# A change to a kernel

A Trainium2 kernel in raw Bass. Each change is traced through the code before it is run; then its result is given, and at the end why.

## The kernel

This version passes the check below. Parts that the changes do not touch are left out, as marked.

~~~python
import concourse.bass as bass
from concourse import mybir
from contextlib import ExitStack
def vit_tower_kernel(nc, x, cls_tok, tok_w, tok_b, w_q, b_q, w_k, b_k, w_v, b_v, w_o, b_o,
                     gate_w, gate_b, w1, b1, w2, b2, out):
    fp32, bf16 = mybir.dt.float32, mybir.dt.bfloat16
    fp32r = mybir.dt.float32r
    i32, u32 = mybir.dt.int32, mybir.dt.uint32
    ALU = mybir.AluOpType
    ACT = mybir.ActivationFunctionType
    AX = mybir.AxisListType
    P = 128
    NI, C, IMG, _ = x.shape
    D, F_IN = tok_w.shape
    KER = 16
    STEP = IMG // KER
    T = STEP * STEP + 1
    H, _, DH = w_q.shape
    HD = H * DH
    E, _, F = w1.shape
    D1 = D - P
# ... lines 22 to 26 left out
    TT = G3 * T
    NT = -(-NI // G3)
    NIT = NT // 2
    NTOK = NI * T
    NPAD = NT * TT
    LAST = NTOK - (NT - 1) * TT
    HC = H // 2
    HB = 4
    NG = H // HB
    KH = F // P
    W2T = 2 * TT
    ROW = D + 2
    REGION = NTOK + P
# ... lines 40 to 44 left out
    assert NTILE % U == 0 and NT % 2 == 0 and ROWS_A * NI == P
# ... lines 46 to 50 left out
    queue = nc.dram_tensor("queue", [(E + 1) * REGION, ROW], fp32).ap()
    ctx = ExitStack()
    with ctx:
# ... lines 54 to 57 left out
        bank = [ctx.enter_context(nc.psum_tensor(f"bank{i}", [P, 512], fp32)) for i in range(8)]
        ident = sb("ident", [P, P])
# ... lines 60 to 65 left out
        idtab = sb("idtab", [P, NT])
# ... lines 67 to 72 left out
        assert 4 * NPAD <= 2 * E * F
        wo = sb("wo", [P, HC, D])
        gw0, gw1 = sb("gw0", [P, E]), sb("gw1", [D1 + 1, E])
# ... lines 76 to 83 left out
        w1bl = w1s[:, :].bitcast(fp32r)[0:D1 + 2, E * F:2 * E * F]
        assert XE + KF * D + 2 * D <= 2 * E * F
        WHI, WLO, WHH, WL1 = range(4)
        with nc.sbuf_tensor("wp", [P, 4, 3 * HD], fp32r) as wp:
            pass
        w2s = sb("w2s", [P, E, KH, D])
        assert 4 * 3 * HD <= E * KH * D
        b2s = sb("b2s", [P, E, D])
        slot0 = sb("slot0", [P, E])
        xq = [sb(f"xq{u}", [P, ROW]) for u in range(U)]
# ... lines 94 to 102 left out
        with ExitStack() as ca:
# ... lines 104 to 107 left out
            wraw0, wraw1 = sba("wraw0", [P, F_IN]), sba("wraw1", [D1, F_IN])
# ... lines 109 to 148 left out
            def _(sp):
# ... lines 150 to 165 left out
                for n, w in enumerate((w_q, w_k, w_v)):
# ... lines 167 to 169 left out
                    for r in range(2):
                        sp.dma_start(wraw[r * D1:(r + 1) * D1, 1, cols].rearrange("c (h e) -> c h e", h=H),
# ... lines 172 to 174 left out
                sp.dma_start(gw1[0:D1, :], gate_w[P:D, :]).then_inc(ld_small, 16)
                sp.dma_start(gw1[D1:D1 + 1, :], gate_b.rearrange("(a e) -> a e", a=1)).then_inc(ld_small, 16)
# ... lines 177 to 182 left out
                for g in range(GROUPS):
# ... lines 184 to 189 left out
                    if g == 1:
# ... lines 191 to 195 left out
                        sp.dma_start(wraw[D1:D1 + 2, 1, :], bqkv_split[:, :]).then_inc(bhl_in, 16)
# ... lines 197 to 203 left out
            def _(act):
# ... lines 205 to 207 left out
                for s in range(TILES_A + 3):
# ... lines 209 to 213 left out
                    if s == 2:
                        act.wait_ge(cls_full, 1)
                        act.wait_ge(const_pool, 5)
                        for part, rows, off in ((XHI, P, 0), (XH1, D1, P), (XHL, D1, P)):
                            last = nc.scalar.copy(xp[0:rows, part, 0:NTOK].rearrange("c (b t) -> c b t", t=T)[:, :, 0],
                                                  bank[7][0:rows, off:off + NI])
                        last.then_inc(xt_out, 1)
# ... lines 221 to 226 left out
                    if n >= 0:
                        g, pj = divmod(n, STEP)
                        act.wait_ge(lt_done, n + 1)
                        for part, rows, off in ((XHI, P, 0), (XH1, D1, P), (XHL, D1, P)):
                            last = nc.scalar.copy(columns(n, part, 0, rows),
                                                  bank[6 + n % 2][0:rows, off:off + P].rearrange("c (r b) -> c r b", r=ROWS_A))
                        last.then_inc(xt_out, 1)
                act.wait_ge(bhl_in, 16)
                nc.scalar.copy(wp[D1:D1 + 2, WL1, :], wraw[D1:D1 + 2, 1, :])
                act.wait_ge(w_acc0, 16)
            @block.gpsimd
            def _(pool):
                pool.memset(ident[:, :], 0.0).then_inc(pool_link, 1)
                pool.wait_ge(pool_link, 1)
                pool.affine_select(out=ident[:, :], in_=ident[:, :], compare_op=ALU.not_equal, fill=1.0,
# ... lines 242 to 245 left out
                pool.memset(xparts[0:D1, XH1, NTOK:NPAD], 0.0).then_inc(const_pool, 1)
                pool.wait_ge(const_pool, 4)
                pool.memset(xparts[D1:P, XH1, :], 1.0).then_inc(const_pool, 1)
# ... lines 249 to 284 left out
            def _(dve):
# ... lines 286 to 304 left out
                def low_tokens(n):
# ... lines 306 to 309 left out
                    nc.vector.tensor_tensor(columns(n, XHL, D1, P), src[0:D1, P:2 * P].rearrange("c (r b) -> c r b", r=ROWS_A),
                                            columns(n, XH1, 0, D1).bitcast(fp32), ALU.subtract).then_inc(xt_low, 1)
                for s in range(TILES_A + 4):
                    if s == 3:
# ... lines 314 to 316 left out
                        nc.vector.tensor_tensor(cls[D1:P, XHL, :], bank[7][0:D1, P:P + NI],
                                                cls[0:D1, XH1, :].bitcast(fp32), ALU.subtract).then_inc(xt_low, 1)
# ... lines 319 to 323 left out
                    if 0 <= m < 6:
                        dve.wait_ge(whi_done, m + 1)
                        cols = slice(m % 3 * HD, (m % 3 + 1) * HD)
                        rows = (P, D1)[m // 3]
                        nc.vector.tensor_tensor(wp[0:rows, (WLO, WL1)[m // 3], cols], wraw[0:rows, m // 3, cols],
                                                wp[0:rows, (WHI, WHH)[m // 3], cols].bitcast(fp32), ALU.subtract)
                    if s == 1:
# ... lines 331 to 337 left out
                        nc.vector.tensor_copy(identb[:, :], ident[0:TT, 0:TT])
                        nc.vector.tensor_copy(idtab[:, :], idtabi[:, :])
                        link(nc.vector.tensor_copy(iota8[:, :], iotai[:, :]))
                        nc.vector.tensor_scalar(slot0[:, :], iota8[:, :], float(REGION), None, ALU.mult).then_inc(const_dve, 1)
# ... lines 342 to 369 left out
            def _(pe):
                pe.wait_ge(const_pool, 1)
                pe.wait_ge(ld_tokw, 32)
                for k in range(KF):
                    nc.tensor.transpose(bank[k][:, 0:P], wraw0[:, k * P:(k + 1) * P], ident[:, :])
                    nc.tensor.transpose(bank[k][:, P:D], wraw1[:, k * P:(k + 1) * P], ident[0:D1, 0:D1]).then_inc(wt_full, 1)
                pe.wait_ge(wt_out, KF)
                for s in range(TILES_A + 3):
                    if s < TILES_A:
# ... lines 379 to 382 left out
                        for k in range(KF):
                            last = nc.tensor.transpose(bank[2 * (s % 2) + k // 4][:, (k % 4) * P:(k % 4 + 1) * P],
                                                       xc[s % 2][:, k * P:(k + 1) * P], ident[:, :])
                        last.then_inc(tr_done, 1)
                    if s == 2:
                        pe.wait_ge(cls_xn, 1)
                        nc.tensor.transpose(bank[7][:, 0:NI], clsn[:, 0:P], ident[0:NI, 0:NI])
                        nc.tensor.transpose(bank[7][0:D1, P:P + NI], clsn[:, P:D], ident[0:NI, 0:NI]).then_inc(cls_full, 1)
                    n = s - 1
                    if 0 <= n < TILES_A:
# ... lines 393 to 396 left out
                        for k in range(KF):
                            last = nc.tensor.matmul(bank[4 + n % 2][:, 0:D], pxt[n % 2][:, k, :], wtok[:, k, :],
                                                    start=(k == 0), stop=(k == KF - 1))
                        last.then_inc(emb_done, 1)
                    n = s - 3
                    if n >= 0:
# ... lines 403 to 405 left out
                        nc.tensor.transpose(bank[6 + n % 2][:, 0:P], xn[n % 2][:, 0:P], ident[:, :])
                        nc.tensor.transpose(bank[6 + n % 2][0:D1, P:2 * P], xn[n % 2][:, P:D], ident[:, :]).then_inc(lt_done, 1)
        PROJ_JOBS, ROT_JOBS, TAIL_JOBS = 5, 6, 6
        with ExitStack() as cb:
            def sbb(name, shape, dt=fp32):
                return cb.enter_context(nc.sbuf_tensor(name, shape, dt))
            def semb(name):
                return cb.enter_context(nc.semaphore(name))
# ... lines 414 to 420 left out
            zt = [sbb(f"zt{j}", [P, HC, TT]) for j in range(2)]
            hb = [sbb(f"hb{j}", [TT, D]) for j in range(2)]
            h2 = [sbb(f"h2{j}", [TT, D]) for j in range(2)]
            stb = [sbb(f"stb{j}", [TT, 6]) for j in range(2)]
# ... lines 425 to 431 stand in the diff
            mx8 = [sbb(f"mx8{j}", [TT, 8]) for j in range(2)]
            ix8 = [sbb(f"ix8{j}", [TT, 8], u32) for j in range(2)]
            ixf = [sbb(f"ixf{j}", [TT, 2]) for j in range(2)]
            msk = [sbb(f"msk{j}", [TT, 2, E]) for j in range(2)]
            mskb = [sbb(f"mskb{j}", [TT, E], bf16) for j in range(2)]
            dl = [sbb(f"dl{j}", [TT, 1]) for j in range(2)]
# ... lines 438 to 444 stand in the diff
            padid = sbb("padid", [P, 1], i32)
            cntf, cnti = sbb("cntf", [1, E]), sbb("cnti", [1, E], i32)
            tilef = sbb("tilef", [1, E])
            cum = [tilef] + [sbb(f"cum{n}", [1, E]) for n in range(1, 4)]
# ... lines 449 to 455 left out
            full = [semb(f"full{b}") for b in range(8)]
            free = [semb(f"free{b}") for b in range(8)]
            xs_ready, row1_done, p_done = semb("xs_ready"), semb("row1_done"), semb("p_done")
            even_done, scored, sub_done, exp_done = semb("even_done"), semb("scored"), semb("sub_done"), semb("exp_done")
# ... lines 460 to 467 stand in the diff
            att_link, tail_link, pool_linkb = semb("att_link"), semb("tail_link"), semb("pool_link_b")
            ld_b1, b1_ready, b1_w, b1_in = semb("ld_b1"), semb("b1_ready"), semb("b1_w"), semb("b1_in")
# ... lines 470 to 475 stand in the diff
            def head_of(g, n):
                return 2 * n + g if g < 2 else 2 * HB + n
            def turn(i, jobs, k):
                return i * jobs + k
            block = cb.enter_context(nc.Block())
            @block.sync
            def _(sp):
                def load_hb(i, j, rows=TT):
                    sp.wait_ge(h2_done, i * 2 + (j + 1))
                    sp.dma_start(hb[j][0:rows, :], resid_rows[bass.ds(i * W2T + j * TT, rows), :]).then_inc(hb_in[j], 16)
                def store_h2(i, j, rows=TT):
                    sp.wait_ge(h2_done, i * 2 + (j + 3))
                    sp.dma_start(acc[bass.ds(i * W2T + j * TT, rows), :], h2[j][0:rows, :]).then_inc(acc_w[j], 16)
                for j in range(2):
                    sp.sem_inc(acc_w[j], 1)
# ... lines 491 to 494 left out
                sp.dma_start(w1b[0:D1, :, :], w1[:, P:D, :].rearrange("e c f -> c e f")).then_inc(ld_w1, 16)
                sp.dma_start(w1b[D1:P, :, :], w1[:, P:D, :].rearrange("e c f -> c e f")).then_inc(ld_w1, 16)
# ... lines 497 to 499 left out
                with sp.Fori(0, NIT - 2) as i:
# ... lines 501 to 503 left out
                store_h2(NIT - 2, 0)
                load_hb(NIT - 1, 0)
                store_h2(NIT - 2, 1)
                load_hb(NIT - 1, 1, LAST)
                sp.wait_ge(b1_w, 32)
                sp.wait_ge(hib_done, E)
                sp.dma_start(w1b[D1:D1 + 2, :, :].rearrange("a e f -> a (e f)"), b1_split[:, :]).then_inc(b1_in, 16)
                store_h2(NIT - 1, 0)
                store_h2(NIT - 1, 1, LAST)
                sp.wait_ge(pads, 1)
                sp.dma_start(queue[E * REGION:E * REGION + P, :], padrow[:, :]).then_inc(pad_w, 16)
                sp.wait_ge(tables, 1)
                for e in range(E // 2):
                    row = sp.value_load(padtab[0:1, e:e + 1], min_val=e * REGION, max_val=e * REGION + NTOK)
                    sp.dma_start(queue[bass.ds(row, P), :], padrow[:, :]).then_inc(pad_w, 16)
# ... lines 519 to 526 stand in the diff
                for j in range(2):
                    sp.wait_ge(acc_w[j], 16 * NIT + 1)
            @block.gpsimd
            def _(pool):
                def copy_tokens(i):
                    nc.gpsimd.tensor_copy(xs[:, :, :], xp[:, :, bass.ds(i * W2T, W2T)]).then_inc(xs_ready, 1)
                def rstd(i, j):
                    pool.wait_ge(mvb_done, i * 2 + (j + 1))
                    settle(pool)
                    nc.gpsimd.tensor_scalar(veb[j][:, :], mvb[j][:, 1:2], EPS, None, ALU.add).then_inc(pool_linkb, 1)
                    pool.wait_ge(pool_linkb, i * 2 + (j + 1))
                    nc.gpsimd.tensor_tensor(rsb[j][:, :], veb[j][:, :], mhalf[0:TT, :], ALU.pow).then_inc(rsb_done, 1)
                def next_tokens(i):
# ... lines 540 to 604 stand in the diff
                    act.wait_ge(full[b], turn(i, jobs, k))
                    nc.scalar.copy(dst, src).then_inc(free[b], 1)
                def qk_out(i, n):
                    drain(i, n % 2, PROJ_JOBS, n // 2 + 1, qk[:, n, :, :].rearrange("p a t -> p (a t)"),
# ... lines 609 to 620 left out
                def x2_out(i, k, j):
                    act.wait_ge(full[7], turn(i, TAIL_JOBS, k))
                    nc.scalar.copy(x2t0[j][:, :], bank[7][:, 0:TT])
                    nc.scalar.copy(x2t1[j][0:D1, :], bank[7][0:D1, TT:2 * TT]).then_inc(free[7], 1)
                def gate_exp(i, j):
                    act.wait_ge(dl_done, i * 2 + (j + 1))
                    nc.scalar.activation(el[j][:, 0:1], dl[j][:, :], ACT.Exp).then_inc(el_done, 1)
# ... lines 628 to 631 left out
                def body(i, tail=True, fill=qk_out, then=lambda n: None):
                    if tail:
                        x2_out(i - 1, 1, 0)
                    probs(i, 0)
                    v_out(i, 0)
                    v_out(i, 1)
                    then(0)
                    pt_out(i, 5, 1, 0)
                    pt_out(i, 6, 1, 1)
                    fill(i + 1, 0)
                    pt_out(i, 5, 2, 2)
                    probs(i, 1)
                    zt_out(i, 6, 2, 0, 0, 4)
                    zt_out(i, 5, 3, 0, 4, 2)
                    if tail:
                        gate_exp(i - 1, 0)
                    fill(i + 1, 1)
                    fill(i + 1, 2)
                    if tail:
                        x2_out(i - 1, 3, 1)
                    fill(i + 1, 3)
                    fill(i + 1, 4)
                    pt_out(i, 6, 3, 0)
                    pt_out(i, 5, 4, 1)
                    if tail:
                        gate_exp(i - 1, 1)
                    fill(i + 1, 5)
                    pt_out(i, 6, 4, 2)
                    then(1)
                    zt_out(i, 6, 5, 1, 0, 4)
                    zt_out(i, 5, 6, 1, 4, 2)
                    then(2)
                for b in range(2):
                    act.sem_inc(free[b], 1)
                for n in range(HC):
                    qk_out(0, n)
                body(0, tail=False)
                with act.Fori(1, NIT - 1) as i:
                    body(i)
# ... lines 671 to 681 left out
                body(NIT - 1, fill=lambda i, n: high_b(n), then=then)
                x2_out(NIT - 1, 1, 0)
                high_a(5)
                high_a(6)
                x2_out(NIT - 1, 3, 1)
                gate_exp(NIT - 1, 0)
                high_a(7)
                gate_exp(NIT - 1, 1)
                act.wait_ge(pads, 1)
                act.wait_ge(tables, 1)
                for e in range(E // 2, E):
                    row = act.value_load(padtab[0:1, e:e + 1], min_val=e * REGION, max_val=e * REGION + NTOK)
                    act.dma_start(queue[bass.ds(row, P), :], padrow[:, :]).then_inc(pad_w2, 16)
                act.wait_ge(pad_w2, 16 * (E // 2))
            @block.vector
            def _(dve):
                ATT_LINKS, TAIL_LINKS = 6, 16
                count = {"att": 0, "tail": 0}
# ... lines 700 to 703 left out
                def link_tail(i, ins):
                    count["tail"] += 1
                    ins.then_inc(tail_link, 1)
                    dve.wait_ge(tail_link, i * TAIL_LINKS + count["tail"])
                def sub_max(i, j):
                    dve.wait_ge(scored, i * 2 + (j + 1))
                    for g in range(NG):
                        sv = bank[2 + g][0:TT, 0:HB * TT].rearrange("q (h k) -> q h k", h=HB)
                        last = nc.vector.reduce_max(mx[j][:, g * HB:(g + 1) * HB], sv, AX.X)
                    link_att(i, last)
                    for g in range(NG):
                        sv = bank[2 + g][0:TT, 0:HB * TT].rearrange("q (h k) -> q h k", h=HB)
                        mb = mx[j][:, g * HB:(g + 1) * HB].rearrange("q (h o) -> q h o", o=1).to_broadcast([TT, HB, TT])
                        last = nc.vector.tensor_tensor(pr[j][:, g * HB:(g + 1) * HB, :], sv, mb, ALU.subtract)
                    last.then_inc(sub_done, 1)
                def norm_probs(i, j):
                    dve.wait_ge(exp_done, i * 2 + (j + 1))
                    link_att(i, nc.vector.reduce_sum(rinv[j][:, :], pr[j][:, :, :], AX.X))
                    link_att(i, nc.vector.reciprocal(rinv[j][:, :], rinv[j][:, :]))
# ... lines 723 to 725 left out
                def o_out(i, b, k, j):
                    dve.wait_ge(full[b], turn(i, ROT_JOBS, k))
                    dve.wait_ge(hb_in[j], (i + 1) * 16)
                    dve.wait_ge(acc_w[j], i * 16 + 1)
                    nc.vector.tensor_tensor(h2[j][:, :], bank[b][0:TT, 0:D], hb[j][:, :], ALU.add).then_inc(free[b], 1)
                    dve.wait_ge(free[b], turn(i, ROT_JOBS, k + 1))
                    nc.vector.bn_stats(stb[j][:, :], h2[j][:, :]).then_inc(h2_done, 1)
# ... lines 733 to 743 stand in the diff
                    nc.vector.tensor_copy(lg[j][:, :], bank[7][0:TT, 0:E]).then_inc(free[7], 1)
                    dve.wait_ge(free[7], turn(i, TAIL_JOBS, k + 1))
                    settle(dve)
                    link_tail(i, nc.vector.max(mx8[j][:, :], lg[j][:, :]))
                    nc.vector.tensor_tensor(dl[j][:, :], mx8[j][:, 1:2], mx8[j][:, 0:1], ALU.subtract).then_inc(dl_done, 1)
                    link_tail(i, nc.vector.max_index(ix8[j][:, :], mx8[j][:, :], lg[j][:, :]))
                    link_tail(i, nc.vector.tensor_copy(ixf[j][:, :], ix8[j][:, 0:2]))
                    for n in range(2):
# ... lines 752 to 758 stand in the diff
                    for n in range(2):
                        last = nc.vector.tensor_tensor_reduce(out=s8[j][:, 1 + n, :], in0=msk[j][:, n, :], in1=s8[j][:, 0, :],
                                                              scale=1.0, scalar=0.0, op0=ALU.mult, op1=ALU.add,
# ... lines 762 to 773 stand in the diff
                    w = w1bl[0:D1, e * F:(e + 1) * F]
                    nc.vector.tensor_tensor(w, w1b[0:D1, e, :], w1bh[0:D1, e * F:(e + 1) * F].bitcast(fp32), ALU.subtract)
                def low_a(e):
                    dve.wait_ge(hia_done, e + 1)
                    w = w1al[:, e * F:(e + 1) * F]
                    nc.vector.tensor_tensor(w, w1a[:, e, :], w1ah[:, e * F:(e + 1) * F].bitcast(fp32), ALU.subtract)
                def low_parts(n0, n1):
                    for n in range(n0, n1):
                        if n < E:
# ... lines 783 to 792 stand in the diff
                    norm_probs(i, 0)
# ... lines 794 to 811 stand in the diff
                    assert count["att"] == ATT_LINKS
                def link(ins):
                    count["tables"] += 1
                    ins.then_inc(link_b, 1)
                    dve.wait_ge(link_b, count["tables"])
                def tables_out():
# ... lines 818 to 834 left out
                    link(nc.vector.scalar_tensor_tensor(rowf[:, :], et[:, :], float(REGION), rowf[:, :], ALU.mult, ALU.add))
# ... lines 836 to 838 left out
                for j in range(2):
                    nc.vector.memset(x2t1[j][D1:D1 + 1, :], 1.0).then_inc(row1_done, 1)
                count["tables"] = 0
                dve.sem_inc(sub_done, 1)
                dve.sem_inc(h2_done, 2)
                for b in (5, 6, 7):
                    dve.sem_inc(free[b], 1)
                dve.wait_ge(ld_b1, 16)
                link(nc.vector.tensor_copy(b1hl[:, 0, :].bitcast(fp32r), b1r[:, :]))
                nc.vector.tensor_tensor(b1hl[:, 1, :].bitcast(fp32r), b1r[:, :], b1hl[:, 0, :], ALU.subtract).then_inc(b1_ready, 1)
# ... lines 849 to 873 stand in the diff
            def _(pe):
                mm = nc.tensor.matmul
                def start(i, b, jobs, k):
                    pe.wait_ge(free[b], turn(i, jobs, k))
                def mm_parts(o, w, x, x_stationary):
                    steps = ((WHI, XHI, P), (WLO, XHI, P), (WHI, XLO, P), (WHH, XHL, P), (WL1, XH1, D1 + 2))
                    for n, (wn, xn_, rows) in enumerate(steps):
                        pair = (w(wn, rows), x(xn_, rows))
                        last = mm(o, *(pair[::-1] if x_stationary else pair), start=(n == 0), stop=(n == len(steps) - 1))
                    return last
                def qk_proj(i, c):
                    b, k = c % 2, c // 2 + 1
                    start(i, b, PROJ_JOBS, k)
                    for n in range(2):
                        o = bank[b][:, n * W2T:(n + 1) * W2T]
                        cols = slice(n * HD + c * P, n * HD + (c + 1) * P)
                        last = mm_parts(o, lambda part, rows: wp[0:rows, part, cols],
                                        lambda part, rows: xp[0:rows, part, bass.ds(i * W2T, W2T)], False)
                    last.then_inc(full[b], 1)
                def v_proj(i, j):
                    for b in range(2):
# ... lines 895 to 897 left out
                        mm_parts(o, lambda part, rows: wp[0:rows, part, cols],
                                 lambda part, rows: xs[0:rows, part, j * TT:(j + 1) * TT], True).then_inc(full[b], 1)
                def scores(i, j):
# ... lines 901 to 903 left out
                    def head(g, n):
                        h = head_of(g, n)
                        rows = slice(DH * (h % 2), DH * (h % 2 + 1))
                        q = qk[rows, h // 2, 0, j * TT:(j + 1) * TT]
                        k = qk[rows, h // 2, 1, j * TT:(j + 1) * TT]
# ... lines 909 to 917 left out
                    for n in range(HB):
                        last = head(1, n)
                    last.then_inc(scored, 1)
                def pt_job(i, b, k, j, g):
                    pe.wait_ge(p_done, i * 2 + (j + 1))
                    start(i, b, ROT_JOBS, k)
                    for n in range(HB):
                        last = nc.tensor.transpose(bank[b][0:TT, n * TT:(n + 1) * TT], pr[j][:, g * HB + n, :], ident[0:TT, 0:TT])
                    last.then_inc(full[b], 1)
                def pv_job(i, b, k, j, chunks, pt_turns):
# ... lines 928 to 930 left out
                    for m, c in enumerate(chunks):
                        for half in range(2):
                            h = 2 * c + half
                            g, n = (half, c) if h < 2 * HB else (2, h - 2 * HB)
                            last = mm(bank[b][DH * half:DH * (half + 1), m * TT:(m + 1) * TT], vs[j][:, h, :], pt[g][:, n, :],
                                      start=True, stop=True)
                    last.then_inc(full[b], 1)
                def o_job(i, b, k, j, zt_turns):
                    for zb, zk in zt_turns:
                        pe.wait_ge(free[zb], turn(i, ROT_JOBS, zk + 1))
                    start(i, b, ROT_JOBS, k)
# ... lines 942 to 952 stand in the diff
                    mm(bank[7][0:TT, 0:E], x2t1[j][:, :], gw1[:, :], start=False, stop=True).then_inc(full[7], 1)
                def rank_job(i, k, j, rows=TT):
                    pe.wait_ge(mask_done, i * 2 + (j + 1))
# ... lines 956 to 967 stand in the diff
                    if tail:
                        gate_job(i - 1, 2, 0)
                    scores(i, 1)
                    v_proj(i, 1)
                    pt_job(i, 5, 1, 0, 0)
                    pt_job(i, 6, 1, 0, 1)
                    if more:
# ... lines 975 to 977 left out
                    pe.wait_ge(free[1], turn(i, PROJ_JOBS, 5))
                    pv_job(i, 6, 2, 0, range(4), [(5, 1), (6, 1)])
                    pv_job(i, 5, 3, 0, range(4, HC), [(5, 2)])
                    if more:
# ... lines 982 to 988 stand in the diff
                        gate_job(i - 1, 4, 1)
                    if more:
                        qk_proj(i + 1, 4)
                    pt_job(i, 6, 3, 1, 0)
                    pt_job(i, 5, 4, 1, 1)
                    if tail:
                        rank_job(i - 1, 5, 0)
                    if more:
# ... lines 997 to 999 left out
                    if tail:
                        rank_job(i - 1, 6, 1)
                    pe.wait_ge(free[0], turn(i, PROJ_JOBS, 6))
                    pe.wait_ge(free[1], turn(i, PROJ_JOBS, 6))
                    pv_job(i, 6, 5, 1, range(4), [(6, 3), (5, 4)])
                    pv_job(i, 5, 6, 1, range(4, HC), [(6, 4)])
                pe.wait_ge(ld_small, 16 * 4)
# ... lines 1007 to 1021 stand in the diff
        with ExitStack() as cc:
            def sbc(name, shape, dt=fp32):
                return cc.enter_context(nc.sbuf_tensor(name, shape, dt))
            def semc(name):
                return cc.enter_context(nc.semaphore(name))
            idx = [sbc(f"idx{u}", [P, 1], u32) for u in range(U)]
# ... lines 1028 to 1030 left out
            xh1 = [sbc(f"xh1{u}", [D1 + 2, P], fp32r) for u in range(2)]
# ... lines 1032 to 1046 left out
            def _(sp):
                def load_rows(t, u):
                    row = sp.value_load(rowtab[0:1, bass.ds(t, 1)], min_val=0, max_val=E * REGION)
                    sp.dma_start(xq[u][:, :], queue[bass.ds(row, P), :]).then_inc(xq_in[u], 16)
                for u in range(1, U):
                    load_rows(u, u)
                with sp.Fori(0, NLOOP - 1) as i:
# ... lines 1054 to 1058 left out
            def _(pool):
                pool.sem_inc(added, U)
                with pool.Fori(0, NLOOP) as i:
                    for u in range(U):
                        pool.wait_ge(y_scaled, i * U + (u + 3))
                        pool.sem_inc(settled, 1)
                        nc.gpsimd.indirect_dma_start(
                            out=acc[:, :], out_offset=bass.IndirectOffsetOnAxis(idx[u][:, :], 0),
                            in_=yout[u][:, :], in_offset=None, bounds_check=NTOK + P - 1, oob_is_err=True,
                            compute_op=ALU.add).then_inc(sent[u], 16)
                        pool.wait_ge(sent[u], i * 16 + 16)
                        pool.sem_inc(added, 1)
            @block.scalar
            def _(act):
                def step(i, u):
                    t = i * U + u
                    act.wait_ge(h_full, t + 1)
                    for n in range(2):
                        last = nc.scalar.activation(hid[:, n * F // 2:(n + 1) * F // 2],
                                                    bank[1 + 2 * (u % 2) + n][:, 0:F // 2], ACT.Gelu)
                    last.then_inc(gelu_done, 1)
# ... lines 1080 to 1089 left out
                act.sem_inc(gelu_done, 1)
                act.sem_inc(y_scaled, 2)
                step(0, 0)
                def body(i, more=True):
                    for u in range(U):
                        rest(i, u)
                        if u < U - 1:
                            step(i, u + 1)
                        elif more:
                            step(i + 1, 0)
                        scale(i, u)
                with act.Fori(0, NLOOP - 1) as i:
                    body(i)
                body(NLOOP - 1, more=False)
            @block.vector
            def _(dve):
                LINKS = 2
                def rows_in(i, u):
# ... lines 1108 to 1111 left out
                    nc.vector.tensor_copy(xh1[v][0:D1, :], bank[0][0:D1, P:2 * P]).then_inc(link_c, 1)
                    nc.vector.tensor_copy(xhl[v][0:D1, :], bank[0][0:D1, P:2 * P]).then_inc(link_c, 1)
                    dve.wait_ge(link_c, t * LINKS + 2)
                    nc.vector.tensor_tensor(xl0[v][:, :], bank[0][:, 0:P], xh0[v][:, :].bitcast(fp32), ALU.subtract)
                    nc.vector.tensor_tensor(xhl[v][D1:P, :], bank[0][0:D1, P:2 * P], xh1[v][0:D1, :].bitcast(fp32),
# ... lines 1117 to 1124 left out
                def add_bias(i, u):
                    t = i * U + u
                    e = dve.value_load(exptab[0:1, bass.ds(t, 1)], min_val=0, max_val=E - 1)
                    dve.wait_ge(y_full, t + 1)
                    dve.wait_ge(y_scaled, t + 1)
                    nc.vector.tensor_tensor(ysum[u % 2][:, :], bank[7][:, 0:D],
                                            b2s[:, :, :].rearrange("p e d -> p (e d)")[:, bass.ds(e * D, D)],
                                            ALU.add).then_inc(y_added, 1)
                for v in range(2):
                    nc.vector.memset(xh1[v][D1:D1 + 2, :].bitcast(fp32), 1.0)
                dve.sem_inc(y_added, 1)
                dve.sem_inc(xt_ready, 1)
                rows_in(0, 0)
                rows_in(0, 1)
                def body(i, more=True):
                    for u in range(U):
                        rest(i, u)
                        if u < U - 2:
                            rows_in(i, u + 2)
                        elif more:
                            rows_in(i + 1, u + 2 - U)
                        add_bias(i, u)
                with dve.Fori(0, NLOOP - 1) as i:
                    body(i)
                body(NLOOP - 1, more=False)
            @block.tensor
            def _(pe):
                mm = nc.tensor.matmul
                w2_f = w2s[:, :, :, :].rearrange("p e k d -> p (e k d)")
                def transpose_rows(i, u):
# ... lines 1155 to 1157 left out
                    nc.tensor.transpose(bank[0][:, 0:P], xq[u][:, 0:P], ident[:, :])
                    nc.tensor.transpose(bank[0][0:D1, P:2 * P], xq[u][:, P:D], ident[:, :]).then_inc(xt_full, 1)
                def up(i, u, e):
# ... lines 1161 to 1163 left out
                    for n in range(2):
                        o = bank[1 + 2 * (u % 2) + n][:, 0:F // 2]
                        cols = bass.ds(e * F + n * F // 2, F // 2)
# ... lines 1167 to 1170 left out
                        last = mm(o, xh1[v][:, :], w1bl[:, cols], start=False, stop=True)
                    last.then_inc(h_full, 1)
                def transpose_hidden(i, u):
                    t = i * U + u
                    pe.wait_ge(gelu_done, t + 2)
                    for k in range(KH):
                        last = nc.tensor.transpose(bank[5 + k // 4][:, (k % 4) * P:(k % 4 + 1) * P],
                                                   hid[:, k * P:(k + 1) * P], ident[:, :])
                        if k in (3, KH - 1):
                            last.then_inc(ht_full, 1)
                def down(i, u, e):
# ... lines 1182 to 1185 left out
                    for k in range(KH):
                        last = mm(bank[7][:, 0:D], hidt[:, k, :], w2_f[:, bass.ds(e * (KH * D) + k * D, D)],
                                  start=(k == 0), stop=(k == KH - 1))
                    last.then_inc(y_full, 1)
                def expert(t):
                    return pe.value_load(exptab[0:1, bass.ds(t, 1)], min_val=0, max_val=E - 1)
                def body(i, more=True):
                    for u in range(U):
                        transpose_hidden(i, u)
                        if u < U - 2:
                            transpose_rows(i, u + 2)
                        elif more:
                            transpose_rows(i + 1, u + 2 - U)
                        if u < U - 1:
                            up(i, u + 1, expert(i * U + u + 1))
                        elif more:
                            up(i + 1, 0, expert((i + 1) * U))
                        down(i, u, expert(i * U + u))
# ... lines 1204 to 1207 left out
                with pe.Fori(0, NLOOP - 1) as i:
                    body(i)
                body(NLOOP - 1, more=False)
# ... lines 1211 to 1229 left out
~~~

## The check

Each version is built for the chip and then run in the instruction-level simulator with its race detector on. The run must end, and the outputs must be finite and agree with the reference within bounds. A version can fail by a data race, a semaphore race, a deadlock, NaN or inf, wrong values, a read of memory that it has not written, or a refusal by the build. The simulator fills memory that was never written with NaN and refuses most reads of bytes that still belong to an earlier tile.

## Change 1, to the kernel above

~~~diff
--- before.py
+++ after.py
@@ -425,7 +425,7 @@
             mvb = [sbb(f"mvb{j}", [TT, 2]) for j in range(2)]
             veb = [sbb(f"veb{j}", [TT, 1]) for j in range(2)]
             rsb = [sbb(f"rsb{j}", [TT, 1]) for j in range(2)]
-            xr = [[sbb(f"xr{j}{k}", [TT, ROW]) for k in range(2)] for j in range(2)]
+            xr = [[[sbb(f"xr{p}{j}{k}", [TT, ROW]) for k in range(2)] for j in range(2)] for p in range(2)]
             x2t0 = [sbb(f"x2t0{j}", [P, TT]) for j in range(2)]
             x2t1 = [sbb(f"x2t1{j}", [D1 + 1, TT]) for j in range(2)]
             lg = [sbb(f"lg{j}", [TT, E]) for j in range(2)]
@@ -438,7 +438,7 @@
             el = [sbb(f"el{j}", [TT, 2]) for j in range(2)]
             s8 = [sbb(f"s8{j}", [TT, 3, E]) for j in range(2)]
             slf = [sbb(f"slf{j}", [TT, 2]) for j in range(2)]
-            sli = [sbb(f"sli{j}", [TT, 2], u32) for j in range(2)]
+            sli = [[sbb(f"sli{p}{j}", [TT, 2], u32) for j in range(2)] for p in range(2)]
             b1r = sbb("b1r", [P, E * F // P])
             b1hl = sbb("b1hl", [P, 2, E * F // P])
             padrow = sbb("padrow", [P, ROW])
@@ -460,8 +460,7 @@
             h2_done, mvb_done, rsb_done, xnb_done = semb("h2_done"), semb("mvb_done"), semb("rsb_done"), semb("xnb_done")
             mask_done, dl_done, el_done = semb("mask_done"), semb("dl_done"), semb("el_done")
             slot_done, row_done = semb("slot_done"), semb("row_done")
-            scat = [semb(f"scat{j}") for j in range(2)]
-            xr_free = [semb(f"xr_free{j}") for j in range(2)]
+            scat = [[semb(f"scat{p}{j}") for j in range(2)] for p in range(2)]
             settled = {e.engine: semb(f"settled{n}") for n, e in enumerate((nc.vector, nc.gpsimd))}
             hb_in = [semb(f"hb_in{j}") for j in range(2)]
             acc_w = [semb(f"acc_w{j}") for j in range(2)]
@@ -470,6 +469,8 @@
             iotas, pads, pad_w, link_b = semb("iotas"), semb("pads"), semb("pad_w"), semb("link_b")
             pad_w2 = semb("pad_w2")
             hia_done, hib_done = semb("hia_done"), semb("hib_done")
+            NPAIR = (NIT - 3) // 2
+            assert NIT % 2 == 1
             def settle(engine):
                 engine.sem_inc(settled[engine.engine], 1)
             POOL_LOW = 3
@@ -519,8 +520,9 @@
                 sp.wait_ge(pad_w, 16 * (E // 2 + 1))
                 sp.wait_ge(pad_w2, 16 * (E // 2))
                 sp.wait_ge(tables, 2)
-                for j in range(2):
-                    sp.wait_ge(scat[j], 32 * NIT)
+                for p in range(2):
+                    for j in range(2):
+                        sp.wait_ge(scat[p][j], 32 * ((NIT + 1 - p) // 2))
                 row = sp.value_load(rowtab[0:1, 0:1], min_val=0, max_val=E * REGION)
                 sp.dma_start(xq[0][:, :], queue[bass.ds(row, P), :]).then_inc(xq_in[0], 16)
                 sp.wait_ge(b1_in, 16)
@@ -540,65 +542,61 @@
                     pool.wait_ge(full[1], turn(i, PROJ_JOBS, PROJ_JOBS))
                     settle(pool)
                     copy_tokens(i + 1)
-                def row_copies(i, j):
+                def row_copies(i, j, p):
                     pool.wait_ge(xnb_done, i * 2 + (j + 1))
                     settle(pool)
-                    nc.gpsimd.tensor_copy(xr[j][1][:, 0:D], xr[j][0][:, 0:D])
+                    nc.gpsimd.tensor_copy(xr[p][j][1][:, 0:D], xr[p][j][0][:, 0:D])
                     for k in range(2):
-                        last = nc.gpsimd.tensor_copy(xr[j][k][:, D + 1:D + 2], idtab[0:TT, bass.ds(i * 2 + j, 1)])
+                        last = nc.gpsimd.tensor_copy(xr[p][j][k][:, D + 1:D + 2], idtab[0:TT, bass.ds(i * 2 + j, 1)])
                     last.then_inc(row_done, 1)
-                def send_rows(i, j, rows=TT):
+                def send_rows(i, j, p, rows=TT):
                     pool.wait_ge(row_done, i * 2 + (j + 1))
                     pool.wait_ge(slot_done, i * 2 + (j + 1))
                     settle(pool)
                     for k in range(2):
                         nc.gpsimd.indirect_dma_start(
-                            out=queue[:, :], out_offset=bass.IndirectOffsetOnAxis(sli[j][0:rows, k:k + 1], 0),
-                            in_=xr[j][k][0:rows, :], in_offset=None,
-                            bounds_check=(E + 1) * REGION - 1, oob_is_err=True).then_inc(scat[j], 16)
+                            out=queue[:, :], out_offset=bass.IndirectOffsetOnAxis(sli[p][j][0:rows, k:k + 1], 0),
+                            in_=xr[p][j][k][0:rows, :], in_offset=None,
+                            bounds_check=(E + 1) * REGION - 1, oob_is_err=True).then_inc(scat[p][j], 16)
                 def low_a(e):
                     pool.wait_ge(hia_done, e + 1)
                     w = w1al[:, e * F:(e + 1) * F]
                     nc.gpsimd.tensor_tensor(w, w1a[:, e, :], w1ah[:, e * F:(e + 1) * F].bitcast(fp32), ALU.subtract)
-                def rows_left(i, j):
-                    pool.wait_ge(scat[j], i * 32 + 32)
-                    pool.sem_inc(xr_free[j], 1)
-                def body(i, tail=True, more=True):
-                    if tail:
-                        row_copies(i - 1, 0)
+                def body(i, p, tail=True, more=True):
+                    if tail:
+                        row_copies(i - 1, 0, 1 - p)
                         rstd(i - 1, 1)
                     if more:
                         next_tokens(i)
                     if tail:
-                        row_copies(i - 1, 1)
-                        send_rows(i - 1, 0)
+                        row_copies(i - 1, 1, 1 - p)
+                        send_rows(i - 1, 0, 1 - p)
                     rstd(i, 0)
                     if tail:
-                        rows_left(i - 1, 0)
-                        send_rows(i - 1, 1)
-                        rows_left(i - 1, 1)
+                        send_rows(i - 1, 1, 1 - p)
                 copy_tokens(0)
-                for j in range(2):
-                    pool.sem_inc(xr_free[j], 1)
                 pool.iota(tii[:, :], pattern=[[1, NTILE]], base=0, channel_multiplier=0).then_inc(iotas, 1)
                 pool.memset(padrow[:, :], 0.0).then_inc(iotas, 1)
                 pool.iota(padid[:, :], pattern=[[0, 1]], base=NTOK, channel_multiplier=1).then_inc(iotas, 1)
                 pool.wait_ge(iotas, 3)
                 pool.tensor_copy(padrow[:, D + 1:D + 2], padid[:, :]).then_inc(pads, 1)
-                body(0, tail=False)
-                with pool.Fori(1, NIT - 1) as i:
-                    body(i)
-                body(NIT - 1, more=False)
-                row_copies(NIT - 1, 0)
+                body(0, 0, tail=False)
+                with pool.Fori(0, NPAIR) as n:
+                    body(n * 2 + 1, 1)
+                    body(n * 2 + 2, 0)
+                body(NIT - 2, (NIT - 2) % 2)
+                body(NIT - 1, (NIT - 1) % 2, more=False)
+                row_copies(NIT - 1, 0, (NIT - 1) % 2)
                 low_a(0)
                 rstd(NIT - 1, 1)
-                row_copies(NIT - 1, 1)
+                row_copies(NIT - 1, 1, (NIT - 1) % 2)
                 for e in range(1, POOL_LOW):
                     low_a(e)
-                send_rows(NIT - 1, 0)
-                send_rows(NIT - 1, 1, LAST)
-                for j in range(2):
-                    rows_left(NIT - 1, j)
+                send_rows(NIT - 1, 0, (NIT - 1) % 2)
+                send_rows(NIT - 1, 1, (NIT - 1) % 2, LAST)
+                for p in range(2):
+                    for j in range(2):
+                        pool.wait_ge(scat[p][j], 32 * ((NIT + 1 - p) // 2))
             @block.scalar
             def _(act):
                 def drain(i, b, jobs, k, dst, src):
@@ -733,11 +731,11 @@
                     dve.wait_ge(h2_done, i * 2 + (j + 3))
                     settle(dve)
                     nc.vector.bn_aggr(mvb[j][:, :], stb[j][:, :]).then_inc(mvb_done, 1)
-                def norm(i, j):
+                def norm(i, j, p, turns):
                     dve.wait_ge(rsb_done, i * 2 + (j + 1))
                     dve.wait_ge(mvb_done, i * 2 + (j + 1))
-                    dve.wait_ge(xr_free[j], i + 1)
-                    nc.vector.tensor_scalar(xr[j][0][:, 0:D], h2[j][:, :], mvb[j][:, 0:1], rsb[j][:, 0:1],
+                    dve.wait_ge(scat[p][j], turns * 32)
+                    nc.vector.tensor_scalar(xr[p][j][0][:, 0:D], h2[j][:, :], mvb[j][:, 0:1], rsb[j][:, 0:1],
                                             ALU.subtract, ALU.mult).then_inc(xnb_done, 1)
                 def route(i, k, j):
                     dve.wait_ge(full[7], turn(i, TAIL_JOBS, k))
@@ -752,7 +750,7 @@
                         last = nc.vector.tensor_scalar(msk[j][:, n, :], iota8[0:TT, :], ixf[j][:, n:n + 1], None, ALU.is_equal)
                     link_tail(i, last)
                     nc.vector.tensor_tensor(mskb[j][:, :], msk[j][:, 0, :], msk[j][:, 1, :], ALU.add).then_inc(mask_done, 1)
-                def slots(i, k, j):
+                def slots(i, k, j, p):
                     dve.wait_ge(full[7], turn(i, TAIL_JOBS, k))
                     link_tail(i, nc.vector.tensor_tensor(s8[j][:, 0, :], bank[7][0:TT, 0:E], slot0[0:TT, :], ALU.add))
                     nc.vector.tensor_tensor(slot0[:, :], bank[7][:, E:2 * E], slot0[:, :], ALU.add).then_inc(free[7], 1)
@@ -762,12 +760,12 @@
                                                               accum_out=slf[j][:, n:n + 1])
                     link_tail(i, last)
                     dve.wait_ge(free[7], turn(i, TAIL_JOBS, k + 1))
-                    nc.vector.tensor_copy(sli[j][:, :], slf[j][:, :])
-                def weights(i, j):
+                    nc.vector.tensor_copy(sli[p][j][:, :], slf[j][:, :])
+                def weights(i, j, p):
                     dve.wait_ge(el_done, i * 2 + (j + 1))
                     link_tail(i, nc.vector.tensor_scalar(el[j][:, 1:2], el[j][:, 0:1], 1.0, None, ALU.add))
-                    link_tail(i, nc.vector.reciprocal(xr[j][0][:, D:D + 1], el[j][:, 1:2]))
-                    nc.vector.tensor_tensor(xr[j][1][:, D:D + 1], el[j][:, 0:1], xr[j][0][:, D:D + 1],
+                    link_tail(i, nc.vector.reciprocal(xr[p][j][0][:, D:D + 1], el[j][:, 1:2]))
+                    nc.vector.tensor_tensor(xr[p][j][1][:, D:D + 1], el[j][:, 0:1], xr[p][j][0][:, D:D + 1],
                                             ALU.mult).then_inc(slot_done, 1)
                 def low_b(e):
                     dve.wait_ge(hib_done, e + 1)
@@ -783,10 +781,10 @@
                             low_b(n)
                         else:
                             low_a(n - E + POOL_LOW)
-                def body(i, tail=True, low=None):
+                def body(i, p, turns=0, tail=True, low=None):
                     count["att"] = count["tail"] = 0
                     if tail:
-                        norm(i - 1, 0)
+                        norm(i - 1, 0, 1 - p, turns)
                     sub_max(i, 0)
                     if tail:
                         o_out(i - 1, 6, 6, 1)
@@ -794,18 +792,18 @@
                     sub_max(i, 1)
                     if tail:
                         route(i - 1, 2, 0)
-                        norm(i - 1, 1)
+                        norm(i - 1, 1, 1 - p, turns)
                     norm_probs(i, 1)
                     if tail:
                         route(i - 1, 4, 1)
-                        slots(i - 1, 5, 0)
-                        weights(i - 1, 0)
+                        slots(i - 1, 5, 0, 1 - p)
+                        weights(i - 1, 0, 1 - p)
                     if low:
                         low(0, 2)
                     o_out(i, 5, 5, 0)
                     if tail:
-                        slots(i - 1, 6, 1)
-                        weights(i - 1, 1)
+                        slots(i - 1, 6, 1, 1 - p)
+                        weights(i - 1, 1, 1 - p)
                         assert count["tail"] == TAIL_LINKS
                     if low:
                         low(2, 5)
@@ -849,25 +847,27 @@
                 dve.wait_ge(iotas, 1)
                 nc.vector.tensor_copy(tif[:, :], tii[:, :])
                 nc.vector.tensor_scalar(first[:, :], iota8[0:1, :], -float(REGION), float(P - 1), ALU.mult, ALU.add)
-                body(0, tail=False)
-                with dve.Fori(1, NIT - 1) as i:
-                    body(i)
-                body(NIT - 1, low=low_parts)
+                body(0, 0, tail=False)
+                with dve.Fori(0, NPAIR) as n:
+                    body(n * 2 + 1, 1, n)
+                    body(n * 2 + 2, 0, n)
+                body(NIT - 2, (NIT - 2) % 2, (NIT - 3) // 2)
+                body(NIT - 1, (NIT - 1) % 2, (NIT - 2) // 2, low=low_parts)
                 last_tail = NIT - 1
                 count["tail"] = 0
-                norm(last_tail, 0)
+                norm(last_tail, 0, last_tail % 2, last_tail // 2)
                 low_parts(5, 9)
                 o_out(last_tail, 6, 6, 1)
                 route(last_tail, 2, 0)
                 low_parts(9, 10)
-                norm(last_tail, 1)
+                norm(last_tail, 1, last_tail % 2, last_tail // 2)
                 low_parts(10, 11)
                 route(last_tail, 4, 1)
-                slots(last_tail, 5, 0)
-                weights(last_tail, 0)
-                slots(last_tail, 6, 1)
+                slots(last_tail, 5, 0, last_tail % 2)
+                weights(last_tail, 0, last_tail % 2)
+                slots(last_tail, 6, 1, last_tail % 2)
                 nc.vector.tensor_copy(padtab[:, :], slot0[0:1, :]).then_inc(tables, 1)
-                weights(last_tail, 1)
+                weights(last_tail, 1, last_tail % 2)
                 tables_out()
                 low_parts(11, 13)
             @block.tensor
@@ -942,11 +942,11 @@
                     for c in range(HC):
                         last = mm(bank[b][0:TT, 0:D], zt[j][:, c, :], wo[:, c, :], start=(c == 0), stop=(c == HC - 1))
                     last.then_inc(full[b], 1)
-                def x2_job(i, k, j):
+                def x2_job(i, k, j, p):
                     pe.wait_ge(xnb_done, i * 2 + (j + 1))
                     start(i, 7, TAIL_JOBS, k)
-                    nc.tensor.transpose(bank[7][:, 0:TT], xr[j][0][:, 0:P], ident[0:TT, 0:TT])
-                    nc.tensor.transpose(bank[7][0:D1, TT:2 * TT], xr[j][0][:, P:D], ident[0:TT, 0:TT]).then_inc(full[7], 1)
+                    nc.tensor.transpose(bank[7][:, 0:TT], xr[p][j][0][:, 0:P], ident[0:TT, 0:TT])
+                    nc.tensor.transpose(bank[7][0:D1, TT:2 * TT], xr[p][j][0][:, P:D], ident[0:TT, 0:TT]).then_inc(full[7], 1)
                 def gate_job(i, k, j):
                     start(i, 7, TAIL_JOBS, k)
                     mm(bank[7][0:TT, 0:E], x2t0[j][:, :], gw0[:, :], start=True, stop=False)
@@ -956,12 +956,12 @@
                     start(i, 7, TAIL_JOBS, k)
                     mm(bank[7][0:TT, 0:E], tri[0:rows, :], mskb[j][0:rows, :], start=True, stop=True)
                     mm(bank[7][:, E:2 * E], onesb[0:rows, :], mskb[j][0:rows, :], start=True, stop=True).then_inc(full[7], 1)
-                def body(i, tail=True, more=True):
+                def body(i, p, tail=True, more=True):
                     pe.wait_ge(free[0], turn(i, PROJ_JOBS, 4))
                     pe.wait_ge(free[1], turn(i, PROJ_JOBS, 4))
                     scores(i, 0)
                     if tail:
-                        x2_job(i - 1, 1, 0)
+                        x2_job(i - 1, 1, 0, 1 - p)
                         o_job(i - 1, 6, 6, 1, [(6, 5), (5, 6)])
                     pe.wait_ge(xs_ready, i + 1)
                     v_proj(i, 0)
@@ -982,7 +982,7 @@
                         qk_proj(i + 1, 1)
                         qk_proj(i + 1, 2)
                     if tail:
-                        x2_job(i - 1, 3, 1)
+                        x2_job(i - 1, 3, 1, 1 - p)
                     if more:
                         qk_proj(i + 1, 3)
                     if tail:
@@ -1007,15 +1007,17 @@
                 for c in range(HC):
                     qk_proj(0, c)
                 pe.wait_ge(row1_done, 2)
-                body(0, tail=False)
-                with pe.Fori(1, NIT - 1) as i:
-                    body(i)
-                body(NIT - 1, more=False)
+                body(0, 0, tail=False)
+                with pe.Fori(0, NPAIR) as n:
+                    body(n * 2 + 1, 1)
+                    body(n * 2 + 2, 0)
+                body(NIT - 2, (NIT - 2) % 2)
+                body(NIT - 1, (NIT - 1) % 2, more=False)
                 last_tail = NIT - 1
                 o_job(last_tail, 6, 6, 1, [(6, 5), (5, 6)])
-                x2_job(last_tail, 1, 0)
+                x2_job(last_tail, 1, 0, last_tail % 2)
                 gate_job(last_tail, 2, 0)
-                x2_job(last_tail, 3, 1)
+                x2_job(last_tail, 3, 1, last_tail % 2)
                 gate_job(last_tail, 4, 1)
                 rank_job(last_tail, 5, 0)
                 rank_job(last_tail, 6, 1, LAST)
~~~

### Trace

1. The diff, hunk by hunk.
   - `xr` becomes `xr[p][j][k]`, eight `[TT, ROW]` fp32 tensors instead of four.
   - `sli` becomes `sli[p][j]`.
   - `scat` becomes four semaphores, and `xr_free` goes.
   - `NPAIR` and an assert that NIT is odd are new.
   - SP's wait on `scat` covers four semaphores.
   - Pool: `row_copies` and `send_rows` take p, `rows_left` goes, and the loop runs in pairs with body(NIT-2) peeled. Closing waits are on `scat[p][j]`.
   - DVE: `norm` waits on `scat[p][j]` at `turns * 32`; `slots` and `weights` take p; the loop is paired.
   - PE: `x2_job` takes p; the loop is paired. SP and ACT keep their single loops.

2. Trip coverage. The old loops covered i = 1..NIT-2. With an odd NIT, say 11, NPAIR = (11-3)//2 = 4. The pairs give n = 0: 1, 2; n = 3: 7, 8. Then body(9) and body(10) follow, with body(0) in front, so each i occurs once, in order. In general the pairs end at 2(NPAIR-1)+2 = NIT-3, and NIT-2 comes next. Pool, DVE and PE use the same split. The ACT loop reaches NIT-2 before its own peeled body. Every counter target is a function of i alone (`i * jobs + k`, `i * 2 + (j + 1)`), so differently shaped loops still agree.

3. Parity. Body i gets p = i%2: 1 for `n * 2 + 1`, 0 for `n * 2 + 2`, `(NIT - 2) % 2` = 1, `(NIT - 1) % 2` = 0. The tail of i-1 uses 1-p. Body 1 uses xr[0] for item 0, body 2 uses xr[1] for item 1, body 10 uses xr[1] for item 9, and the final tail uses xr[0] for item 10. Does any consumer pick another set? Pool's `row_copies(i - 1, 0, 1 - p)`, PE's `x2_job(i - 1, 1, 0, 1 - p)` and DVE's `norm`, `slots` and `weights` all pass 1-p, and the drains all pass item parity. They agree.

4. The value of `turns`. It must equal the number of earlier items of the same parity.
   - Body 2n+1 handles item 2n: n earlier evens, passed n.
   - Body 2n+2 handles item 2n+1: n earlier odds, passed n.
   - Body 9 handles item 8: 4 earlier, passed (11-3)//2 = 4.
   - Body 10 handles item 9: odds 1, 3, 5, 7, passed 9//2 = 4.
   - The tail handles item 10: 5 earlier, passed 10//2 = 5.
   
   Each item posts two DMAs of 16 on one `scat[p][j]`, so the target 32*turns is exactly all earlier traffic of that set.

5. Can different increments meet that wait? The Trainium skill (DMA page) warns that two DMAs in flight on one semaphore may fill each other's count. Here the value before the next send cannot exceed 32*turns, so the target needs every increment of both k DMAs. Could a newer send be in flight during DVE's wait? `send_rows` for that item first has `pool.wait_ge(slot_done, i * 2 + (j + 1))`, and that increment comes from `weights`, after `norm` in DVE's program. The new increments are ordered behind the wait. Splitting by p is what makes this hold, since the other parity's sends are in flight on another semaphore.

6. Final totals. Parity 0 with NIT = 11: items 0, 2, ..., 10, six; (11+1-0)//2 = 6. Parity 1: five; (11+1-1)//2 = 5. SP's and Pool's waits on `scat` name 192 and 160, both reachable and both the maximum.

7. Reuse of `xr[p][j][0]`. DVE rewrites columns 0:D at item m+2. Old readers are the scatter, Pool's copy and PE's transposes. The scatter is closed by `dve.wait_ge(scat[p][j], turns * 32)`. Pool's copy precedes its `row_done` wait, which precedes the scatter. PE's transposes raise `full[7]`, ACT's `x2_out` follows, then the gate, and DVE's `route` waits on the gate before `weights(m)`; DVE is past that before item m+2.

8. Reuse of `xr[p][j][1]` and the id column. With `rows_left` gone, what stops Pool overwriting rows still being sent? `pool.wait_ge(xnb_done, i * 2 + (j + 1))`, incremented by the `norm` that waited for the scatters of m-2. `weights` writes column D later on DVE, behind the same wait. `sli[p][j]` is rewritten in `slots`, also after that item's `norm`. No write escapes.

9. Bytes inside one item. `row_copies` reads columns 0:D and writes 0:D and D+1; `weights` writes D. All of ROW is filled in each set: `norm` and the copy give 0:D, `reciprocal` and the product D, the id copies D+1. The scatter waits for both `row_done` and `slot_done`. The new p = 1 buffers therefore have every byte written under that name before item 1 is sent.

10. The DRAM side. More scatters are now in flight: (m,0), (m,1) and perhaps those of m+1. Do they hit the same rows of `queue`? A slot is `slot0` plus rank, and `slot0` advances by the counts every time, so each token and expert pair owns a row. Pad rows start at the final `slot0` (`padtab`), past the data, and the first pad block lies at E*REGION. If the detector took each scatter as all of `queue`, the two k DMAs and the tail's unseparated `send_rows(NIT - 1, 0)` and `send_rows(NIT - 1, 1, LAST)` would already collide. Those two pairs were in the passing code, so row identity is what counts.

11. Deadlock. Norm of item m waits for scatters of m-2. Pool issues these in body m-1, needing `slot_done` of m-2 from DVE body m-1. DVE's norm of m stands in body m+1. The dependence points backwards, so there is no cycle. In the first pair n = 0 and the target is 0.

12. `rsb` and `mvb` stay single per j. `rstd(i, 0)` waits on `mvb_done` of item i, raised by DVE after `norm(i - 1, 0)`. Removing `rows_left` shortens Pool's path, yet this wait stays. `copy_tokens` keeps its `full[1]` wait. `idtab` is read-only here. The link counters reset in each `body`, and `i * TAIL_LINKS` still follows i.

13. Build. Four more `[TT, ROW]` tensors cost 4*4*ROW bytes per partition, plus 16 for `sli`. ROW = D+2 with D under 256 keeps this near 3 to 4 KiB. The total cannot be formed, because many allocations and the shapes are left out. Semaphores: +2 and -2, no growth. The engines and operand kinds are unchanged; index expressions such as `(n * 2 + 1) * 2 + j` stay affine. NIT's parity is not printed, so the assert is a small open risk.

14. Weighing. No fault was found in ordering, counts or values. The riskiest new access is DVE's write of `xr[p][j][0]` while older scatters may be reading; `dve.wait_ge(scat[p][j], turns * 32)` closes it, with `xnb_done` carrying the order to Pool. What remains open is SBUF space. The forecast is a pass.

Verdict before the run: it passes the check (chance of passing: 84 in 100).

### Result

The version passed the check. It also gave the right result on a Trainium2 chip.

## Why change 1 passed

A near version failed with a data race:

~~~text
RaceCondition: Single-core race (core 0)
WRITE(sli0) without proper synchronization with prior op READ(sli0) that updates scat0 to 16, but this WRITE only waited on scat0 >= 0.
Prior Instruction I-1428 :  PL DMACopy out=[dt.float32@queue_set:[[194, 22464], [1, 194]]] in=[dt.float32@xr000_set:[[194, 111], [1, 194]], dt.uint32@sli0_set:[[2, 111], [1, 1]], R[Pool_val_22463_1426]] queue=qPoolDynamic mode=Copy oob_is_err=True cce_op=AluOpType.bypass single_packet=False ant_dge_precooked=False  update:S[scat0]+=16
Current Instruction I-2187 : DVE TensorCopy wait:S[free7]>=12 out=[dt.uint32@sli0_set:[[2, 111], [1, 2]]] in=[dt.float32@slf0_set:[[2, 111], [1, 2]]] 
~~~

From that version to this one (the hunks that bear on the fault; 4 others are left out):

~~~diff
--- before.py
+++ after.py
@@ -439,5 +439,5 @@
             s8 = [sbb(f"s8{j}", [TT, 3, E]) for j in range(2)]
             slf = [sbb(f"slf{j}", [TT, 2]) for j in range(2)]
-            sli = [sbb(f"sli{j}", [TT, 2], u32) for j in range(2)]
+            sli = [[sbb(f"sli{p}{j}", [TT, 2], u32) for j in range(2)] for p in range(2)]
             b1r = sbb("b1r", [P, E * F // P])
             b1hl = sbb("b1hl", [P, 2, E * F // P])
@@ -461,5 +461,5 @@
             mask_done, dl_done, el_done = semb("mask_done"), semb("dl_done"), semb("el_done")
             slot_done, row_done = semb("slot_done"), semb("row_done")
-            scat = [semb(f"scat{j}") for j in range(2)]
+            scat = [[semb(f"scat{p}{j}") for j in range(2)] for p in range(2)]
             settled = {e.engine: semb(f"settled{n}") for n, e in enumerate((nc.vector, nc.gpsimd))}
             hb_in = [semb(f"hb_in{j}") for j in range(2)]
@@ -555,7 +556,7 @@
                     for k in range(2):
                         nc.gpsimd.indirect_dma_start(
-                            out=queue[:, :], out_offset=bass.IndirectOffsetOnAxis(sli[j][0:rows, k:k + 1], 0),
+                            out=queue[:, :], out_offset=bass.IndirectOffsetOnAxis(sli[p][j][0:rows, k:k + 1], 0),
                             in_=xr[p][j][k][0:rows, :], in_offset=None,
-                            bounds_check=(E + 1) * REGION - 1, oob_is_err=True).then_inc(scat[j], 16)
+                            bounds_check=(E + 1) * REGION - 1, oob_is_err=True).then_inc(scat[p][j], 16)
                 def low_a(e):
                     pool.wait_ge(hia_done, e + 1)
@@ -730,9 +732,8 @@
                     settle(dve)
                     nc.vector.bn_aggr(mvb[j][:, :], stb[j][:, :]).then_inc(mvb_done, 1)
-                def norm(i, j, p, reused=True):
+                def norm(i, j, p, turns):
                     dve.wait_ge(rsb_done, i * 2 + (j + 1))
                     dve.wait_ge(mvb_done, i * 2 + (j + 1))
-                    if reused:
-                        dve.wait_ge(scat[j], i * 32 - 32)
+                    dve.wait_ge(scat[p][j], turns * 32)
                     nc.vector.tensor_scalar(xr[p][j][0][:, 0:D], h2[j][:, :], mvb[j][:, 0:1], rsb[j][:, 0:1],
                                             ALU.subtract, ALU.mult).then_inc(xnb_done, 1)
@@ -750,5 +751,5 @@
                     link_tail(i, last)
                     nc.vector.tensor_tensor(mskb[j][:, :], msk[j][:, 0, :], msk[j][:, 1, :], ALU.add).then_inc(mask_done, 1)
-                def slots(i, k, j):
+                def slots(i, k, j, p):
                     dve.wait_ge(full[7], turn(i, TAIL_JOBS, k))
                     link_tail(i, nc.vector.tensor_tensor(s8[j][:, 0, :], bank[7][0:TT, 0:E], slot0[0:TT, :], ALU.add))
@@ -760,5 +761,5 @@
                     link_tail(i, last)
                     dve.wait_ge(free[7], turn(i, TAIL_JOBS, k + 1))
-                    nc.vector.tensor_copy(sli[j][:, :], slf[j][:, :])
+                    nc.vector.tensor_copy(sli[p][j][:, :], slf[j][:, :])
                 def weights(i, j, p):
                     dve.wait_ge(el_done, i * 2 + (j + 1))
@@ -792,9 +793,9 @@
                     if tail:
                         route(i - 1, 2, 0)
-                        norm(i - 1, 1, 1 - p, reused)
+                        norm(i - 1, 1, 1 - p, turns)
                     norm_probs(i, 1)
                     if tail:
                         route(i - 1, 4, 1)
-                        slots(i - 1, 5, 0)
+                        slots(i - 1, 5, 0, 1 - p)
                         weights(i - 1, 0, 1 - p)
                     if low:
@@ -802,5 +803,5 @@
                     o_out(i, 5, 5, 0)
                     if tail:
-                        slots(i - 1, 6, 1)
+                        slots(i - 1, 6, 1, 1 - p)
                         weights(i - 1, 1, 1 - p)
                         assert count["tail"] == TAIL_LINKS
~~~

The weakest place is a scatter that outlives its pair of trips: Pool no longer waits in `rows_left`, so DVE may rewrite what a DMA still reads. It holds because `dve.wait_ge(scat[p][j], turns * 32)` stands in `norm`, ahead of that item's writes of `xr[p][j]` and `sli[p][j]`, and asks for every earlier scatter of the same parity.

The near version gave `xr` a parity but kept one `sli[j]`. Its wait, `dve.wait_ge(scat[j], i * 32 - 32)`, asks by count for no more than items up to i-2, which is too little for one buffer. For i = 1 it is 0, the message's "only waited on scat0 >= 0". The blamed TensorCopy waits for `free7` >= 12 = 1*6+6, so it is `nc.vector.tensor_copy(sli[j][:, :], slf[j][:, :])` for item 1, j = 0. The prior DMACopy updates scat0 to 16, so it is item 0's first scatter, which reads its offsets from `sli0`. Now item 1 writes `sli[1][0]`.

The rule comes from the message: a compute write, on another engine than the one that issued the DMA, needs a wait that covers the DMA's read. The DMA page agrees that only the full count shows completion, and it warns about DMAs in flight sharing a semaphore. The split of `scat` by parity keeps newer scatters out of the count; a failure from that sharing alone was not run.

The trace in hindsight. The forecast was right. Step 8 decided it, with steps 4 and 5: `sli[p][j]` is rewritten only after a `norm` that waited for all earlier scatters of its set. Recounted for NIT = 11: `turns` is 4, 4 and 5 at the end, and the final totals are 6*32 = 192 and 5*32 = 160. The message gives ROW = 194, so the `xr` growth is 16*194 = 3104 bytes, inside the range of step 13. Step 10's "row identity is what counts" was a guess about the detector, and step 13's space and parity of NIT rested on left-out lines. The result settles space and the assert, and shows that the overlapping scatters into `queue` are accepted; it does not show by which rule.

To carry over. When a wait for a DMA is relaxed from the previous trip to the one before it, check that every operand the DMA reads and that this wait alone guards against a rewrite, the offset table included, has two copies, and that the other copy's DMAs cannot fill the awaited count.
